# A change to a kernel

A Trainium2 kernel in raw Bass. Each change is traced through the code before it is run; then its result is given, and at the end why.

## The inputs

From the reference program:

~~~python
kernel_name = 'mk_seq_postln_d1_jaxref_r4_32d902'
_drawn_inputs = setup_inputs
def setup_inputs(seed: int=0):
    np.random.seed(seed)
    _w = jnp.asarray
    def _L0_attn_setup():
        import jax, jax.numpy as jnp
        import numpy as np
        B, N, D_IN, D_OUT, HEADS = (4, 1024, 256, 256, 16)
        D_HEAD = D_OUT // HEADS
        key = jax.random.key(seed)
        ks = jax.random.split(key, 5)
        x = jax.random.normal(ks[0], (B, N, D_IN), dtype=jnp.float32)
        s_in = 1.0 / np.sqrt(D_IN)
        s_out = 1.0 / np.sqrt(D_OUT)
        Wq = jax.random.normal(ks[1], (D_IN, D_OUT), dtype=jnp.float32) * s_in
        Wk = jax.random.normal(ks[2], (D_IN, D_OUT), dtype=jnp.float32) * s_in
        Wv = jax.random.normal(ks[3], (D_IN, D_OUT), dtype=jnp.float32) * s_in
        Wo = jax.random.normal(ks[4], (D_OUT, D_OUT), dtype=jnp.float32) * s_out
        bo = jnp.zeros((D_OUT,), dtype=jnp.float32)
        return {'x': x, 'Wq': Wq, 'Wk': Wk, 'Wv': Wv, 'Wo': Wo, 'bo': bo}
    _L0_attn_in = _L0_attn_setup()
    def _L0_ffn_setup():
        import jax, jax.numpy as jnp
        import numpy as np
        TOP_K = 2
        CAP_FACTOR = 1.25
        def _gelu(x):
            return 0.5 * x * (1.0 + jnp.tanh(jnp.sqrt(2.0 / jnp.pi) * (x + 0.044715 * x ** 3)))
        key = jax.random.key(seed)
        ks = jax.random.split(key, 6)
        B, S, D, F, E = (4, 512, 256, 1024, 8)
        return {'hidden_states': jax.random.normal(ks[0], (B, S, D), dtype=jnp.float32), 'wr': jax.random.normal(ks[1], (E, D), dtype=jnp.float32) * 0.02, 'w1': jax.random.normal(ks[2], (E, D, F), dtype=jnp.float32) * 0.02, 'b1': jnp.zeros((E, F), dtype=jnp.float32), 'w2': jax.random.normal(ks[3], (E, F, D), dtype=jnp.float32) * 0.02, 'b2': jnp.zeros((E, D), dtype=jnp.float32)}
    _L0_ffn_in = _L0_ffn_setup()
    _d = {'L0_attn_x': _L0_attn_in['x'], 'L0_attn_Wq': _L0_attn_in['Wq'], 'L0_attn_Wk': _L0_attn_in['Wk'], 'L0_attn_Wv': _L0_attn_in['Wv'], 'L0_attn_Wo': _L0_attn_in['Wo'], 'L0_attn_bo': _L0_attn_in['bo'], 'L0_ffn_wr': _L0_ffn_in['wr'], 'L0_ffn_w1': _L0_ffn_in['w1'], 'L0_ffn_b1': _L0_ffn_in['b1'], 'L0_ffn_w2': _L0_ffn_in['w2'], 'L0_ffn_b2': _L0_ffn_in['b2']}
    _x0 = _d['L0_attn_x']
    _d['L0_attn_x'] = jax.random.normal(jax.random.fold_in(jax.random.key(seed), 1), (16, 1024, 256), dtype=_x0.dtype)
    del _x0
    return _d
def setup_inputs(seed=0):
    import zlib
    import numpy as np
    out = dict(_drawn_inputs(seed))
    spreads = {'L0_attn_bo': (0.0, 0.1), 'L0_ffn_b1': (0.0, 0.306), 'L0_ffn_b2': (0.0, 0.1)}
    factors = {'L0_attn_Wq': 8.0, 'L0_attn_Wk': 8.0, 'L0_attn_Wv': 8.0, 'L0_attn_Wo': 8.0}
    for name, (base, spread) in spreads.items():
        noise = np.random.default_rng([zlib.crc32(name.encode()), seed]).standard_normal(out[name].shape)
        drawn = base * np.exp(spread * noise) if base else spread * noise
        out[name] = jnp.asarray(drawn.astype(out[name].dtype))
    for name, factor in factors.items():
        out[name] = (out[name] * factor).astype(out[name].dtype)
    return out
~~~

## The kernel

This version passes the check below. Parts that the changes do not touch are left out, as marked.

~~~python
import numpy as np
import concourse.bass as bass
from concourse import mybir
from contextlib import ExitStack
def build(nc, x, x_t, wq, wk, wv_t, wo, wo_t, bo, bo_t, wr_t, w1, b1_t, w2, b2, out):
    F = mybir.dt.float32
    R = mybir.dt.float32r
    I = mybir.dt.int32
    ALU = mybir.AluOpType
    ACT = mybir.ActivationFunctionType
    X = mybir.AxisListType.X
    NB, N, D = x.shape
    E, _, FF = w1.shape
    P = 128
    T = NB * N
    TILES = N // P
    PAIRS = TILES // 2
    DK = D // P
    FT = FF // P
    CAP = max(8, int(T * 2 // E * 1.25))
    SLOTS = E * CAP
    TCOLS = SLOTS // P
    BLK = 256
    UNITS = 4
    BT = BLK // P
    BLOCKS = CAP // BLK
    HEADS = 16
    CTX_SCALE = 1.0 / float(np.sqrt(D // HEADS)) / D
    EPS = 1e-5
    DROPPED = float(2 ** 23)
# ... lines 31 to 33 left out
    x1_dram = nc.dram_tensor("x1_rows", (T + BLK, D), F, kind="Internal").ap()
    EW = 4
    table_dram = nc.dram_tensor("slot_table", (SLOTS, EW), I, kind="Internal").ap()
# ... lines 37 to 39 left out
    table_rows = table_dram.rearrange("(p c) w -> p (c w)", p=P)
    outer = ExitStack()
    with outer:
        def sem(name):
            return outer.enter_context(nc.semaphore(name))
        def sems(name, n):
            return [sem(f"{name}{i}") for i in range(n)]
        apart = sem("apart")
        def wait_apart(eng, which, value):
            eng.wait_ge(which, value)
            eng.sem_inc(apart, 1)
        def keep(name, shape, dt=F):
            return outer.enter_context(nc.sbuf_tensor(name, shape, dt))
        ident = keep("ident", [P, P])
# ... lines 54 to 62 left out
        def load_expert(sp, e):
            sp.dma_start(w_raw[:, 0:W1].rearrange("p (k f) -> p k f", k=DK),
                         w1[e, :, :].rearrange("(k p) f -> p k f", p=P)).then_inc(w_loaded, 16)
            sp.dma_start(w_raw[:, W1:2 * W1].rearrange("p (k d) -> p k d", k=FT),
                         w2[e, :, :].rearrange("(k p) d -> p k d", p=P)).then_inc(w_loaded, 16)
        with ExitStack() as phase:
            def sb(name, shape, dt=F):
                return phase.enter_context(nc.sbuf_tensor(name, shape, dt))
            def ps(name, shape):
                return phase.enter_context(nc.psum_tensor(name, shape, F))
            DX = D + E
# ... lines 74 to 173 left out
            def batches(eng, body, peeled=1):
                for pair in range(peeled):
                    for u in range(2):
                        body(pair, u, pair == 0 and u == 0, False)
                with eng.Fori(peeled, NB // 2 - 1) as pair:
                    for u in range(2):
                        body(pair, u, False, False)
                for u in range(2):
                    body(NB // 2 - 1, u, False, u == 1)
            block_a = phase.enter_context(nc.Block())
            @block_a.sync
            def _(sp):
                def load_xt(b, k):
                    sp.dma_start(xt_raw[:, k * N:(k + 1) * N], xt_rows[b][:, k, :]).then_inc(xt_loaded, 16)
                def load_x(b, u, j):
                    two = slice(2 * j, 2 * j + 2)
                    sp.dma_start(x_raw[u][:, two, 0:D], x_rows[b].rearrange("p (t d) -> p t d", d=D)[:, two, :]).then_inc(x_loaded[u], 16)
                def column_chunks(w):
                    return w.rearrange("(k p) d -> p k d", p=P)
# ... lines 193 to 212 left out
                sp.wait_ge(pads_made, 2)
                sp.dma_start(table_rows, pad_entries[:, :, :].rearrange("p c w -> p (c w)")).then_inc(pads_stored, 16)
                for t in range(BT):
                    sp.dma_start(x1_dram[T + t * P:T + (t + 1) * P, :], zero_rows[:, :]).then_inc(pads_stored, 16)
                load_expert(sp, 0)
                sp.dma_start(b1_sb[:, :], b1_t).then_inc(bias_loaded, 16)
# ... lines 219 to 221 left out
                def rows_half(b, half):
                    return b.rearrange("p (t d) -> p t d", d=D)[:, half * TILES // 2:(half + 1) * TILES // 2, :]
                def store_alone(b, half):
                    sp.wait_ge(alone_done, 2 * b + half + 1)
                    sp.dma_start(rows_half(out_store[b], half), alone[:, half * TILES // 2:(half + 1) * TILES // 2, :]).then_inc(alone_stored, 16)
                def store_x1(b, u, half):
                    sp.wait_ge(x1_done, 2 * b + half + 1)
                    sp.dma_start(rows_half(x1_store[b], half), x1_sb[u][:, half * TILES // 2:(half + 1) * TILES // 2, 0:D]).then_inc(x1_stored[u], 16)
                def body(pair, u, x_left=True, xt_left=True, second=False):
                    b = pair * 2 + u
                    if x_left:
# ... lines 233 to 266 left out
            def _(pool):
                count = [0]
                def made(ins):
                    count[0] += 1
                    ins.then_inc(const_step, 1)
                    pool.wait_ge(const_step, count[0])
# ... lines 273 to 286 left out
                made(nc.gpsimd.tensor_copy(slot_next[:, :], slot_base[:, :]))
                made(nc.gpsimd.tensor_scalar(slot_end[:, :], slot_base[:, :], float(CAP), None, ALU.add))
                nc.gpsimd.memset(minus_half[:, :], -0.5).then_inc(consts_made, 1)
                nc.gpsimd.memset(zero_rows[:, :], 0.0).then_inc(pads_made, 1)
# ... lines 291 to 294 left out
                def norm_chain(b):
                    if not (isinstance(b, int) and b == 0):
                        pool.wait_ge(x1_done, 2 * b)
                    wait_apart(pool, mean_done, b + 1)
                    nc.gpsimd.tensor_scalar(rstd[:, :], mean_var[:, :, 1], EPS, None, ALU.add).then_inc(norm_step, 1)
                    pool.wait_ge(norm_step, 3 * b + 1)
                    nc.gpsimd.tensor_tensor(rstd[:, :], rstd[:, :], minus_half[:, :], ALU.pow).then_inc(norm_step, 1)
                    pool.wait_ge(norm_step, 3 * b + 2)
                    nc.gpsimd.tensor_tensor(nshift[:, :], mean_var[:, :, 0], rstd[:, :], ALU.mult).then_inc(norm_step, 1)
                    wait_apart(pool, norm_step, 3 * b + 3)
                    nc.gpsimd.tensor_scalar(nshift[:, :], nshift[:, :], -1.0, None, ALU.mult).then_inc(norm_ready, 1)
                def norm_again(b, u):
                    if not (isinstance(b, int) and b < 2):
                        pool.wait_ge(alone_done, 2 * b - 2)
                    nc.gpsimd.tensor_tensor(again[u][:, :], mean_var[:, :, 1], rstd[:, :], ALU.mult).then_inc(again_step, 1)
                    pool.wait_ge(again_step, 3 * b + 1)
                    nc.gpsimd.tensor_tensor(again[u][:, :], again[u][:, :], rstd[:, :], ALU.mult).then_inc(again_step, 1)
                    wait_apart(pool, again_step, 3 * b + 2)
                    nc.gpsimd.tensor_scalar(again[u][:, :], again[u][:, :], EPS, None, ALU.add).then_inc(again_step, 1)
                    pool.wait_ge(again_step, 3 * b + 3)
                    nc.gpsimd.tensor_tensor(again[u][:, :], again[u][:, :], minus_half[:, :], ALU.pow).then_inc(again_done, 1)
                def scatter(b, u):
                    wait_apart(pool, slots_ready, b + 1)
                    for t in range(TILES):
                        for c in range(2):
                            pool.indirect_dma_start(
                                out=table_dram, out_offset=bass.IndirectOffsetOnAxis(ap=where[u][:, c, t:t + 1], axis=0),
                                in_=entry[u][:, c, t, :], in_offset=None,
                                bounds_check=SLOTS - 1, oob_is_err=False).then_inc(entries_written[u], 16)
                pool.wait_ge(pads_stored, 16 * (1 + BT))
                def body(pair, u, first, last):
                    b = pair * 2 + u
                    if not first:
                        norm_chain(b - 1)
                        norm_again(b - 1, 1 - u)
                        scatter(b - 1, 1 - u)
                batches(pool, body, peeled=2)
                norm_chain(NB - 1)
                norm_again(NB - 1, 1)
                scatter(NB - 1, 1)
                for u in range(2):
                    pool.wait_ge(entries_written[u], 16 * 2 * TILES * (NB // 2))
            @block_a.scalar
            def _(act):
                def split_xt_hi(b, u, first=False):
                    act.wait_ge(xt_loaded, 32 * (b + 1))
                    if not first:
                        act.wait_ge(k_ready, PAIRS * (b - 1))
                    nc.scalar.activation(xt_hi[u], xt_raw[:, :], ACT.Copy).then_inc(xt_hi_done, 1)
                def k_softmax(b, u, o):
                    act.wait_ge(k_max_done, DK * b + o + 1)
                    nc.scalar.activation(k_exp[:, o, :], k_ps[:, :], ACT.Exp, bias=nk_max[:, u, o:o + 1],
                                         accum_out=zk[:, u, o:o + 1]).then_inc(k_exp_done, 1)
                def q_softmax(b, u, j, x_free=None):
                    act.wait_ge(q_max_done, PAIRS * b + j + 1)
                    for t in (2 * j, 2 * j + 1):
                        nc.scalar.activation(q_exp[u][:, t, :], q_ps[:, t % 2, 0:D], ACT.Exp,
                                             bias=nq_max[:, u, t:t + 1], accum_out=zq[:, u, t:t + 1]).then_inc(q_exp_done, 1)
                    if x_free is not None:
                        act.wait_ge(r_done, x_free)
                    nc.scalar.activation(x_raw[u][:, 2 * j:2 * j + 2, D:DX], q_ps[:, :, D:DX], ACT.Copy).then_inc(lx_done, 1)
                def normalize(b, u, half):
                    if half == 0:
                        act.wait_ge(norm_ready, b + 1)
                    for t in range(half * TILES // 2, (half + 1) * TILES // 2):
                        ins = nc.scalar.activation(x1_sb[u][:, t, 0:D], x1_sb[u][:, t, 0:D], ACT.Identity,
                                                   bias=nshift[:, t:t + 1], scale=rstd[:, t:t + 1])
                    ins.then_inc(x1_done, 1)
                def renormalize(b, u):
                    act.wait_ge(again_done, b + 1)
                    if not (isinstance(b, int) and b == 0):
                        act.wait_ge(alone_stored, 32 * b)
                    for half in range(2):
                        for t in range(half * TILES // 2, (half + 1) * TILES // 2):
                            ins = nc.scalar.activation(alone[:, t, :], x1_sb[u][:, t, 0:D], ACT.Copy, scale=again[u][:, t:t + 1])
                        ins.then_inc(alone_done, 1)
                def gate_exp(b):
                    act.wait_ge(gap_ready, b + 1)
                    nc.scalar.activation(gap_exp[:, :], gap[:, :], ACT.Exp).then_inc(gap_exp_done, 1)
# ... lines 374 to 380 left out
                def split_weights_hi(half):
                    if half == 0:
                        act.wait_ge(w_loaded, 32)
                        act.wait_ge(k_ready, PAIRS * NB)
                    nc.scalar.activation(w_hi[0][:, half * W1:(half + 1) * W1], w_raw[:, half * W1:(half + 1) * W1],
                                         ACT.Copy).then_inc(w_hi_done, 1)
                def body(pair, u, first, last):
                    b = pair * 2 + u
                    more = not last
                    split_next = not (isinstance(pair, int) and pair == NB // 2 - 1)
                    def kt_out(j):
                        act.wait_ge(kt_ready, PAIRS * b + j + 1)
                        if j >= 2:
                            act.wait_ge(kt_used, PAIRS * b + j - 1)
                        elif not first:
                            act.wait_ge(kt_used, PAIRS * b)
                        nc.scalar.activation(kt[:, j % 2, :], t_ps[:, j % 2, :], ACT.Copy).then_inc(kt_done, 1)
                    def qt(j):
                        act.wait_ge(qt_ready, PAIRS * b + j + 1)
                        if j >= 2:
                            act.wait_ge(o_ready, TILES * b + 2 * j - 2)
                        elif not first:
                            act.wait_ge(o_ready, TILES * b - 2 + 2 * j)
                        nc.scalar.activation(qt_hi[:, j % 2, :], t_ps[:, j % 2, :], ACT.Copy).then_inc(qt_hi_done, 1)
# ... lines 405 to 454 left out
            def _(dve):
                V = nc.vector
# ... lines 457 to 468 left out
                def split_xt_lo(b, u):
                    dve.wait_ge(xt_hi_done, b + 1)
                    V.tensor_tensor(xt_lo[u], xt_raw[:, :], xt_hi[u].bitcast(F), ALU.subtract).then_inc(xt_lo_done, 1)
# ... lines 472 to 478 left out
                def k_maximum(b, u, o):
                    dve.wait_ge(k_ready, PAIRS * b + 2 * o + 2)
                    V.reduce_max(nk_max[:, u, o:o + 1], k_ps[:, :], X, negate=True).then_inc(k_max_done, 1)
                def q_maximum(b, u, j):
                    dve.wait_ge(q_ready, PAIRS * b + j + 1)
                    V.reduce_max(nq_max[:, u, 2 * j:2 * j + 2], q_ps[:, :, 0:D], X, negate=True).then_inc(q_max_done, 1)
                for j in range(PAIRS):
                    if j == 1:
# ... lines 487 to 501 left out
                ROUTE_STEPS = 25
                def router(b, u, state):
                    logit = x1_sb[u][:, :, D:DX]
                    def step(ins):
                        ins.then_inc(route_step, 1)
                        state["k"] += 1
                        dve.wait_ge(route_step, ROUTE_STEPS * b + state["k"])
# ... lines 509 to 523 left out
                    def scale_gap():
                        dve.wait_ge(norm_ready, b + 1)
                        V.tensor_tensor(gap[:, :], gap[:, :], rstd[:, :], ALU.mult).then_inc(gap_ready, 1)
                    def ranked():
                        dve.wait_ge(rank_ready, b + 1)
                        step(V.tensor_tensor(slot[:, :, :], rank_ps, over_tiles(slot_next[:, :]), ALU.add))
                        V.tensor_tensor(slot_next[:, :], slot_next[:, :], total_ps, ALU.add)
                    def place():
                        step(V.tensor_tensor(late[:, :, :], slot[:, :, :], over_tiles(slot_end[:, :]), ALU.is_ge))
                        step(V.scalar_tensor_tensor(slot[:, :, :], late[:, :, :], DROPPED, slot[:, :, :], ALU.mult, ALU.add))
# ... lines 534 to 554 left out
                    def gates():
                        gate = entry[u][:, :, :, 2].bitcast(F)
                        dve.wait_ge(gap_exp_done, b + 1)
                        step(V.tensor_scalar(gate_sum[:, :], gap_exp[:, :], 1.0, None, ALU.add))
                        step(V.reciprocal(gate[:, 0, :], gate_sum[:, :]))
                        V.tensor_tensor(gate[:, 1, :], gap_exp[:, :], gate[:, 0, :], ALU.mult).then_inc(slots_ready, 1)
                        assert state["k"] == ROUTE_STEPS, state["k"]
                    return choose, scale_gap, ranked, place, address, gates
                def split_weights_lo(half):
                    part = slice(half * W1, (half + 1) * W1)
                    dve.wait_ge(w_hi_done, half + 1)
                    V.tensor_tensor(w_lo[0][:, part], w_raw[:, part], w_hi[0][:, part].bitcast(F), ALU.subtract).then_inc(w_split, 1)
                def statistics(b, u):
                    for t in range(TILES):
                        V.bn_stats(stats[:, t, :], x1_sb[u][:, t, 0:D]).then_inc(stats_done, 1)
                    if not (isinstance(b, int) and b == 0):
                        dve.wait_ge(again_done, b)
                    wait_apart(dve, stats_done, TILES * (b + 1))
                    for t in range(TILES):
                        ins = V.bn_aggr(mean_var[:, t, :], stats[:, t, :])
                    ins.then_inc(mean_done, 1)
                def body(pair, u, first, last):
                    b = pair * 2 + u
                    prev = pair if u == 1 else pair - 1
# ... lines 579 to 596 left out
                    dve.wait_ge(z_done, 3 * b + 2)
                    V.tensor_scalar(rzk[:, :], rzk[:, :], CTX_SCALE, None, ALU.mult).then_inc(z_done, 1)
                    if not first:
                        scale_gap()
# ... lines 601 to 620 left out
                    def qt(j):
                        dve.wait_ge(qt_hi_done, PAIRS * b + j + 1)
                        V.tensor_tensor(qt_lo[:, j % 2, :], t_ps[:, j % 2, :], qt_hi[:, j % 2, :].bitcast(F),
                                        ALU.subtract).then_inc(qt_lo_done, 1)
                    def residual(j):
                        if j == 0:
                            dve.wait_ge(lx_done, PAIRS * (b + 1))
                            if not (isinstance(pair, int) and pair == 0):
                                dve.wait_ge(x1_stored[u], 32 * pair)
                                dve.wait_ge(alone_done, 2 * b - 2)
                        for t in (2 * j, 2 * j + 1):
                            dve.wait_ge(o_ready, TILES * b + t + 1)
                            V.scalar_tensor_tensor(x1_sb[u][:, t, :], y_at[t % 2], rzq[:, t:t + 1], x_raw[u][:, t, :],
                                                   ALU.mult, ALU.add).then_inc(r_done, 1)
# ... lines 635 to 663 left out
                def plan_next(ins):
                    nonlocal steps
                    ins.then_inc(plan_step, 1)
                    steps += 1
                    dve.wait_ge(plan_step, steps)
# ... lines 669 to 680 left out
            def _(pe):
                def product(dst, a, b, start, stop):
                    nc.tensor.matmul(dst, a[0], b[0], start=start, stop=False)
                    nc.tensor.matmul(dst, a[0], b[1], start=False, stop=False)
                    return nc.tensor.matmul(dst, a[1], b[0], start=False, stop=stop)
# ... lines 686 to 690 left out
                def k_logits(b, u, j, start_of_all=False):
                    o, h = j // 2, j % 2
                    if h == 0 and not (start_of_all and o == 0):
                        pe.wait_ge(k_exp_done, DK * b + o)
                    for i in range(3 * DK):
                        k, part = i // 3, i % 3
                        w = (wk_hi, wk_hi, wk_lo)[part]
                        v = (xt_hi, xt_lo, xt_hi)[part][u]
                        ins = nc.tensor.matmul(k_ps[:, h * 512:(h + 1) * 512], w[:, k, o * P:(o + 1) * P],
                                               v[:, k * N + h * 512:k * N + (h + 1) * 512], start=(i == 0), stop=(i == 3 * DK - 1))
                    ins.then_inc(k_ready, 1)
                def q_logits(b, u, j, start_of_all=False):
                    if j == 0:
                        pe.wait_ge(xt_lo_done, b + 1)
                    if not (start_of_all and j == 0):
                        pe.wait_ge(lx_done, PAIRS * b + j)
                    for i in range(2):
                        t = 2 * j + i
                        for k in range(DK):
                            c = k * N + t * P
                            ins = product(q_ps[:, i, 0:DX], (xt_hi[u][:, c:c + P], xt_lo[u][:, c:c + P]),
                                          (wq_hi[:, k, :], wq_lo[:, k, :]), k == 0, k == DK - 1)
                    ins.then_inc(q_ready, 1)
                def rank(b):
                    pe.wait_ge(mask_ready, b + 1)
                    nc.tensor.matmul(total_ps, ones_r[:, :], mask_sum[:, :], start=True, stop=True)
                    nc.tensor.matmul(rank_ps, tri_r[:, :], mask_sum[:, :].rearrange("p (a e) -> p a e", a=1).broadcast_to([P, TILES, E]),
                                     start=True, stop=False)
                    for t in range(TILES - 1):
                        ins = nc.tensor.matmul(rank_ps[:, t + 1:TILES, :], ident_r[:, :],
                                               mask[:, t:t + 1, :].broadcast_to([P, TILES - 1 - t, E]),
                                               start=False, stop=(t == TILES - 2))
                    ins.then_inc(rank_ready, 1)
                def body(pair, u, first, last):
                    b = pair * 2 + u
                    more = not last
# ... lines 727 to 780 left out
                    def maps():
                        pe.wait_ge(g_lo_done, b + 1)
                        for o in range(DK):
                            for i in range(DK):
                                ins = product(m_ps[o], (g_hi[:, i, o * P:(o + 1) * P], g_lo[:, i, o * P:(o + 1) * P]),
                                              (wvo_hi[:, i, :], wvo_lo[:, i, :]), i == 0, i == DK - 1)
                        ins.then_inc(m_ready, 1)
                    def q_next(j):
                        if more:
                            q_logits(b + 1, 1 - u, j)
                    def k_next(j):
                        if more:
                            k_logits(b + 1, 1 - u, j)
# ... lines 794 to 833 left out
                for i in range(DK):
                    for o in range(DK):
                        ins = nc.tensor.matmul(m_ps[i], wv_in[:, o, i * P:(i + 1) * P], wo_in[:, o, :],
                                               start=(o == 0), stop=(o == DK - 1))
                ins.then_inc(wvo_ready, 1)
# ... lines 839 to 841 left out
        with ExitStack() as phase:
            def sb(name, shape, dt=F):
                return phase.enter_context(nc.sbuf_tensor(name, shape, dt))
            def ps(name, shape):
                return phase.enter_context(nc.psum_tensor(name, shape, F))
            w_hi[1] = sb("w_hi1", [P, 2 * DK * FF], R)
            w_lo[1] = sb("w_lo1", [P, 2 * DK * FF], R)
            table_in = sb("table_in", [P, TCOLS, EW], I)
            table = sb("table", [P, BT + TCOLS + 2 * BT, EW], I)
            pick_idx, base_idx, put_idx = (sb(f"{n}_idx", [P, BT], I) for n in ("pick", "base", "put"))
            gate = sb("gate", [P, BT, 2])
            part = sb("part", [P, BT])
# ... lines 854 to 856 left out
            sb("spare", [P, 32])
            rows = sb("rows", [P, BT, D])
            xt_hi, xt_lo = sb("bt_hi", [P, DK, BLK], R), sb("bt_lo", [P, DK, BLK], R)
            h_hi = sb("h_hi", [P, UNITS, 2 * BLK], R)
            h_lo = sb("h_lo", [P, UNITS, 2 * BLK], R)
            b2_sb = sb("b2_sb", [P, E * D])
            y_raw = sb("y_raw", [P, BT, D])
            y = sb("y", [P, BT, D])
            x1_next = sb("x1_next", [P, BT, D])
            base = sb("base", [P, BT, D])
            h_ps = ps("h_ps", [P, UNITS, 2 * BLK])
            y_ps = ps("y_ps", [P, BT, D])
            t_ps = ps("tb_ps", [P, 2 * BLK])
            table_loaded, table_padded = sem("table_loaded"), sem("table_padded")
            idx_ready, gathered = sem("idx_ready"), sem("gathered")
            put_done, put_ready = sem("put_done"), sem("put_ready")
            next_done, base_done, base_loaded = sem("next_done"), sem("base_done"), sem("base_loaded")
            var_done, root_done = sem("var_done"), sem("root_done")
            sum_step, pick_ready, base_ready, gate_ready = sem("sum_step"), sem("pick_ready"), sem("base_ready"), sem("gate_ready")
            xt_ready, bt_hi_done, bt_lo_done = sem("xt_ready"), sem("bt_hi_done"), sem("bt_lo_done")
            h_ready, gelu_done, h_hi_done, h_lo_done, h_used = (
                sem("h_ready"), sem("gelu_done"), sem("h_hi_done"), sem("h_lo_done"), sem("h_used"))
            y_raw_done, y_done, b2_loaded = sem("y_raw_done"), sem("y_done"), sem("b2_loaded")
            STEPS = 6
            block_b = phase.enter_context(nc.Block())
            def blocks_of(eng, e):
                return (eng.value_load(plan[0:1, bass.ds(e, 1)], min_val=5, max_val=BLOCKS),
                        eng.value_load(plan[0:1, bass.ds(e + E, 1)], min_val=0, max_val=(E - 1) * BLOCKS))
            def all_blocks(eng):
                return eng.value_load(plan[0:1, 2 * E:2 * E + 1], min_val=5 * E, max_val=E * BLOCKS)
            def experts(eng, body, between=None, first_body=None):
                with eng.Fori(0, E // 2) as half:
                    for eu in range(2):
                        if between is not None:
                            between(half, eu)
                        blocks, before = blocks_of(eng, half * 2 + eu)
                        if first_body is not None:
                            first_body(before, half * 2 + eu, eu)
                        with eng.Fori(0 if first_body is None else 1, blocks) as block:
                            body(before + block, half * 2 + eu, eu)
            def column(n, w):
                return table[:, bass.ds(n * BT, BT), w]
            @block_b.sync
            def _(sp):
                sp.dma_start(table_in[:, :, :].rearrange("p c w -> p (c w)"), table_rows).then_inc(table_loaded, 16)
                sp.dma_start(b2_sb[:, :], b2.rearrange("(a e) d -> a (e d)", a=1).broadcast_to([P, E * D])).then_inc(b2_loaded, 16)
                with sp.Fori(0, E - 1) as e:
                    sp.wait_ge(w_split, 2 + 8 * 2 * e)
                    load_expert(sp, e + 1)
            @block_b.gpsimd
            def _(pool):
                G = nc.gpsimd
                G.memset(table[:, 0:BT, :], 0).then_inc(table_padded, 1)
                G.memset(table[:, BT + TCOLS:, :], 0).then_inc(table_padded, 1)
                G.memset(minus_half[:, :], -0.5).then_inc(table_padded, 1)
                pool.wait_ge(table_padded, 3)
                for w in range(2):
                    G.iota(table[:, 0:BT, w], pattern=[[P, BT]], base=T, channel_multiplier=1).then_inc(table_padded, 1)
                    G.iota(table[:, BT + TCOLS:, w].rearrange("p (a t) -> p a t", t=BT), pattern=[[0, 2], [P, BT]], base=T, channel_multiplier=1).then_inc(table_padded, 1)
                pool.wait_ge(table_padded, 7)
                pool.wait_ge(table_loaded, 16)
                EC = CAP // P
                G.tensor_copy(table[:, BT:BT + EC, :], table_in[:, 0:EC, :]).then_inc(table_padded, 1)
                pool.wait_ge(table_padded, 8)
                def gather(n):
                    pool.wait_ge(next_done, n)
                    wait_apart(pool, pick_ready, n + 1)
                    for t in range(BT):
                        pool.indirect_dma_start(
                            out=rows[:, t, :], out_offset=None, in_=x1_dram,
                            in_offset=bass.IndirectOffsetOnAxis(ap=pick_idx[:, t:t + 1], axis=0)).then_inc(gathered, 16)
                def root(n):
                    pool.wait_ge(var_done, n + 1)
                    G.tensor_tensor(rstd[:, :], rstd[:, :], minus_half[:, :], ALU.pow).then_inc(root_done, 1)
                def take_up_sums(n):
                    pool.wait_ge(base_done, n + 1)
                    wait_apart(pool, base_ready, n + 1)
                    for t in range(BT):
                        pool.indirect_dma_start(
                            out=base[:, t, :], out_offset=None, in_=out_dram,
                            in_offset=bass.IndirectOffsetOnAxis(ap=base_idx[:, t:t + 1], axis=0),
                            bounds_check=T - 1, oob_is_err=False).then_inc(base_loaded, 16)
                def put(n):
                    wait_apart(pool, y_done, n + 1)
                    for t in range(BT):
                        pool.indirect_dma_start(
                            out=out_dram, out_offset=bass.IndirectOffsetOnAxis(ap=put_idx[:, t:t + 1], axis=0),
                            in_=y[:, t, :], in_offset=None,
                            bounds_check=T - 1, oob_is_err=False).then_inc(put_done, 16)
                G.tensor_copy(put_idx[:, :], table[:, 0:BT, 0]).then_inc(table_padded, 1)
                G.tensor_copy(pick_idx[:, :], table[:, BT:2 * BT, 0]).then_inc(pick_ready, 1)
                pool.wait_ge(y_raw_done, 1)
                wait_apart(pool, table_padded, 9)
                pool.indirect_dma_start(
                    out=out_dram, out_offset=bass.IndirectOffsetOnAxis(ap=put_idx[:, 0:1], axis=0),
                    in_=y_raw[:, 0, :], in_offset=None,
                    bounds_check=T - 1, oob_is_err=False).then_inc(put_done, 16)
                wait_apart(pool, pick_ready, 1)
                for t in range(BT):
                    pool.indirect_dma_start(
                        out=rows[:, t, :], out_offset=None, in_=x1_dram,
                        in_offset=bass.IndirectOffsetOnAxis(ap=pick_idx[:, t:t + 1], axis=0)).then_inc(gathered, 16)
                for e in range(1, E):
                    before = pool.value_load(plan[0:1, E + e:E + e + 1], min_val=5 * e, max_val=e * BLOCKS)
                    G.tensor_copy(table[:, bass.ds(before * BT + BT, EC), :],
                                  table_in[:, e * EC:(e + 1) * EC, :]).then_inc(table_padded, 1)
                    pool.wait_ge(table_padded, 9 + e)
                def first_body(n, e, eu):
                    gather(n + 1)
                    root(n)
                    put(n)
                    pool.wait_ge(put_done, 16 * BT * (n + 1) + 16)
                    take_up_sums(n)
                def body(n, e, eu):
                    gather(n + 1)
                    root(n)
                    take_up_sums(n)
                    put(n)
# ... lines 975 to 978 left out
                pool.wait_ge(put_done, 16 * BT * (total + 1) + 16)
                pool.wait_ge(gathered, 16 * BT * (total + 1))
            @block_b.scalar
            def _(act):
                def split_hi(n):
                    act.wait_ge(xt_ready, n + 1)
                    nc.scalar.activation(xt_hi[:, :, :].rearrange("p k n -> p (k n)"), t_ps[:, :], ACT.Copy).then_inc(bt_hi_done, 1)
                def lay_base(n):
                    act.wait_ge(sum_step, STEPS * n + 1)
                    act.wait_ge(next_done, n + 1)
                    nc.scalar.activation(base[:, :, :], x1_next[:, :, :], ACT.Copy).then_inc(base_done, 1)
                def keep_rows(n):
                    if not (isinstance(n, int) and n == 0):
                        act.wait_ge(base_done, n)
                    act.wait_ge(gathered, 16 * BT * (n + 1))
                    nc.scalar.activation(x1_next[:, :, :], rows[:, :, :], ACT.Copy).then_inc(next_done, 1)
                split_hi(0)
                keep_rows(0)
                def body(n, e, eu, late_base=0):
                    for g in range(UNITS):
                        wait_apart(act, h_ready, n * UNITS + g + 1)
                        for i in range(2):
                            half = h_ps[:, g, i * BLK:(i + 1) * BLK]
                            nc.scalar.activation(half, half, ACT.Gelu_apprx_tanh,
                                                 bias=b1_sb[:, bass.ds(e * FT + 2 * g + i, 1)]).then_inc(gelu_done, 1)
                        act.wait_ge(gelu_done, n * FT + 2 * g + 2)
                        nc.scalar.activation(h_hi[:, g, :], h_ps[:, g, :], ACT.Copy).then_inc(h_hi_done, 1)
                        if g == late_base:
                            lay_base(n)
                    split_hi(n + 1)
                    keep_rows(n + 1)
                with act.Fori(0, E // 2) as half:
                    for eu in range(2):
                        e = half * 2 + eu
                        blocks, before = blocks_of(act, e)
                        body(before, e, eu)
                        body(before + 1, e, eu, 2)
                        with act.Fori(2, blocks) as block:
                            body(before + block, e, eu)
            @block_b.vector
            def _(dve):
                V = nc.vector
                V.memset(base[:, :, :], 0.0)
                V.memset(y_raw[:, :, :], 0.0).then_inc(y_raw_done, 1)
                def split_lo(n):
                    dve.wait_ge(bt_hi_done, n + 1)
                    V.tensor_tensor(xt_lo[:, :, :].rearrange("p k n -> p (k n)"), t_ps[:, :],
                                    xt_hi[:, :, :].rearrange("p k n -> p (k n)").bitcast(F), ALU.subtract).then_inc(bt_lo_done, 1)
                def pick(n):
                    V.tensor_copy(pick_idx[:, :], column(n + 1, 0)).then_inc(pick_ready, 1)
                def gates(n):
                    V.tensor_copy(gate[:, :, :], table[:, bass.ds(n * BT, BT), 2:4].bitcast(F)).then_inc(gate_ready, 1)
                    dve.wait_ge(gate_ready, n + 1)
                    V.tensor_scalar(part[:, :], gate[:, :, 1], -1.0, 1.0, ALU.mult, ALU.add).then_inc(put_ready, 1)
                def add_up(n):
                    dve.wait_ge(y_raw_done, n + 1)
                    dve.wait_ge(put_ready, n + 1)
                    if not (isinstance(n, int) and n == 0):
                        dve.wait_ge(base_loaded, 16 * BT * n)
                    for t in range(BT):
                        ins = V.scalar_tensor_tensor(y_raw[:, t, :], y_raw[:, t, :], gate[:, t, 0:1], base[:, t, :],
                                                     ALU.mult, ALU.add)
                    ins.then_inc(sum_step, 1)
                def base_of(n):
                    V.tensor_copy(base_idx[:, :], column(n + 1, 1)).then_inc(base_ready, 1)
                def spread(n):
                    dve.wait_ge(sum_step, STEPS * n + 1)
                    for t in range(BT):
                        ins = V.bn_stats(stats[:, t, :], y_raw[:, t, :])
                    ins.then_inc(sum_step, 1)
                    wait_apart(dve, sum_step, STEPS * n + 2)
                    for t in range(BT):
                        ins = V.bn_aggr(mean_var[:, t, :], stats[:, t, :])
                    ins.then_inc(sum_step, 1)
                    dve.wait_ge(sum_step, STEPS * n + 3)
                    V.tensor_scalar(rstd[:, :], mean_var[:, :, 1], EPS, None, ALU.add).then_inc(var_done, 1)
                    V.tensor_tensor(mean[:, :], mean_var[:, :, 0], gate[:, :, 1], ALU.mult).then_inc(sum_step, 1)
                def factors(n):
                    dve.wait_ge(root_done, n + 1)
                    V.tensor_tensor(rstd[:, :], rstd[:, :], gate[:, :, 1], ALU.mult).then_inc(sum_step, 1)
                    dve.wait_ge(sum_step, STEPS * n + 5)
                    V.tensor_tensor(rstd[:, :], rstd[:, :], part[:, :], ALU.add).then_inc(sum_step, 1)
                def finish_rows(n):
                    dve.wait_ge(sum_step, STEPS * n + 6)
                    wait_apart(dve, put_done, 16 * BT * n + 16)
                    V.tensor_copy(put_idx[:, :], column(n, 0))
                    for t in range(BT):
                        ins = V.tensor_scalar(y[:, t, :], y_raw[:, t, :], mean[:, t:t + 1], rstd[:, t:t + 1], ALU.subtract, ALU.mult)
                    ins.then_inc(y_done, 1)
                split_lo(0)
                dve.wait_ge(b2_loaded, 16)
                dve.wait_ge(table_padded, 9 + E - 1)
                pick(1)
                gates(0)
                CH = 2 * DK * FF // 8
                def body(n, e, eu, turn=None, split=False):
                    late = turn == 1
                    if not late:
# ... lines 1077 to 1079 left out
                    for g in range(UNITS):
                        dve.wait_ge(h_hi_done, n * UNITS + g + 1)
                        V.tensor_tensor(h_lo[:, g, :], h_ps[:, g, :], h_hi[:, g, :].bitcast(F), ALU.subtract).then_inc(h_lo_done, 1)
                        if late and g == 1:
                            add_up(n)
# ... lines 1085 to 1102 left out
                    wait_apart(dve, h_used, (n + 1) * UNITS)
                    V.tensor_tensor(y_raw[:, :, :], y_ps[:, :, :],
                                    b2_sb[:, bass.ds(e * D, D)].rearrange("p (a d) -> p a d", a=1).broadcast_to([P, BT, D]),
                                    ALU.add).then_inc(y_raw_done, 1)
                def expert(half, eu, last):
                    e = half * 2 + eu
                    blocks, before = blocks_of(dve, e)
                    for turn in range(4):
                        body(before + turn, e, eu, turn, not last)
                    with dve.Fori(4, blocks) as block:
                        body(before + block, e, eu)
# ... lines 1114 to 1116 left out
                expert(E // 2 - 1, 0, False)
                expert(E // 2 - 1, 1, True)
                total = all_blocks(dve)
                add_up(total)
                spread(total)
                factors(total)
                finish_rows(total)
            @block_b.tensor
            def _(pe):
                def transpose_rows(n):
                    pe.wait_ge(gathered, 16 * BT * (n + 1))
                    for k in range(DK):
                        for t in range(BT):
                            c = k * BLK + t * P
                            ins = nc.tensor.transpose(t_ps[:, c:c + P], rows[:, t, k * P:(k + 1) * P], ident[:, :])
                    ins.then_inc(xt_ready, 1)
                transpose_rows(0)
                def between(half, eu):
                    wait_apart(pe, w_split, 2 + 16 * (half * 2 + eu))
                def body(n, e, eu):
                    def up(g):
                        if g == 0:
                            pe.wait_ge(bt_lo_done, n + 1)
                        for f in (2 * g, 2 * g + 1):
                            for i in range(3 * DK):
                                k, part = i // 3, i % 3
                                w = (w_hi, w_hi, w_lo)[part][eu]
                                v = (xt_hi, xt_lo, xt_hi)[part]
                                c = k * FF + f * P
                                ins = nc.tensor.matmul(h_ps[:, g, (f % 2) * BLK:(f % 2 + 1) * BLK], w[:, c:c + P], v[:, k, :],
                                                       start=(i == 0), stop=(i == 3 * DK - 1))
                        ins.then_inc(h_ready, 1)
                    def down(g):
                        pe.wait_ge(h_lo_done, n * UNITS + g + 1)
                        if g == 0:
                            pe.wait_ge(y_raw_done, n + 1)
                        for f in (2 * g, 2 * g + 1):
                            c = W1 + f * D
                            for t in range(BT):
                                h = (f % 2) * BLK + t * P
                                for part in range(3):
                                    w = (w_hi, w_hi, w_lo)[part][eu]
                                    v = (h_hi, h_lo, h_hi)[part]
                                    ins = nc.tensor.matmul(y_ps[:, t, :], v[:, g, h:h + P], w[:, c:c + D],
                                                           start=(f == 0 and t == 0 and part == 0),
                                                           stop=(f == FT - 1 and t == BT - 1 and part == 2),
                                                           skip_group_check=True)
                        ins.then_inc(h_used, 1)
                    up(0)
                    up(1)
                    up(2)
                    up(3)
                    down(0)
                    transpose_rows(n + 1)
                    down(1)
                    down(2)
                    down(3)
                experts(pe, body, between)
def kernel(L0_attn_x, L0_attn_Wq, L0_attn_Wk, L0_attn_Wv, L0_attn_Wo, L0_attn_bo,
# ... lines 1176 to 1179 left out
    NB, N, D = x.shape
    P, TILES = 128, N // 128
    E, FF = L0_ffn_b1.shape
# ... lines 1183 to 1194 left out
    args = [nc.dram_tensor(f"in_{n}", a.shape, mybir.dt.from_np(a.dtype), kind="ExternalInput").ap() for n, a in arrays.items()]
    out = nc.dram_tensor("out", (NB, N, D), mybir.dt.float32, kind="ExternalOutput").ap()
# ... lines 1197 to 1200 left out
~~~

## The check

Each version is built for the chip and then run in the instruction-level simulator with its race detector on. The run must end, and the outputs must be finite and agree with the reference within bounds. A version can fail by a data race, a semaphore race, a deadlock, NaN or inf, wrong values, a read of memory that it has not written, or a refusal by the build. The simulator fills memory that was never written with NaN and refuses most reads of bytes that still belong to an earlier tile. The race detector takes semaphore waits and drains, with what follows from them, as order. Queue order serves between TensorE's matmuls and transposes, except in the row-tile case below; on another engine it does not order a compute instruction's write after an earlier compute instruction's read, whatever the distance. It also counts as data races, when nothing orders them, two engines on one PSUM bank and 32-partition quadrant, reads included; two matmuls from different row tiles of one tiling mode into one bank and quadrant; and two Pool instructions in which different Q7 cores both read or both write the same 16 partitions, the cores being counted from each operand's start partition. A wait on an engine's compute instruction covers its earlier compute instructions. Most reads of SBUF or PSUM bytes last written under another tensor's name are refused, padding included.

## Change 1, to the kernel above

~~~diff
--- before.py
+++ after.py
@@ -313,9 +313,9 @@
                     nc.gpsimd.tensor_scalar(again[u][:, :], again[u][:, :], EPS, None, ALU.add).then_inc(again_step, 1)
                     pool.wait_ge(again_step, 3 * b + 3)
                     nc.gpsimd.tensor_tensor(again[u][:, :], again[u][:, :], minus_half[:, :], ALU.pow).then_inc(again_done, 1)
-                def scatter(b, u):
+                def scatter(b, u, tiles=range(TILES)):
                     wait_apart(pool, slots_ready, b + 1)
-                    for t in range(TILES):
+                    for t in tiles:
                         for c in range(2):
                             pool.indirect_dma_start(
                                 out=table_dram, out_offset=bass.IndirectOffsetOnAxis(ap=where[u][:, c, t:t + 1], axis=0),
@@ -327,10 +327,11 @@
                     if not first:
                         norm_chain(b - 1)
                         norm_again(b - 1, 1 - u)
-                        scatter(b - 1, 1 - u)
+                        scatter(b - 1, 1 - u, range(TILES - 1 if last else TILES))
                 batches(pool, body, peeled=2)
                 norm_chain(NB - 1)
                 norm_again(NB - 1, 1)
+                scatter(NB - 2, 0, [TILES - 1])
                 scatter(NB - 1, 1)
                 for u in range(2):
                     pool.wait_ge(entries_written[u], 16 * 2 * TILES * (NB // 2))
@@ -867,7 +868,7 @@
             h_ps = ps("h_ps", [P, UNITS, 2 * BLK])
             y_ps = ps("y_ps", [P, BT, D])
             t_ps = ps("tb_ps", [P, 2 * BLK])
-            table_loaded, table_padded = sem("table_loaded"), sem("table_padded")
+            table_loaded, tables_loaded, table_padded = sem("table_loaded"), sem("tables_loaded"), sem("table_padded")
             idx_ready, gathered = sem("idx_ready"), sem("gathered")
             put_done, put_ready = sem("put_done"), sem("put_ready")
             next_done, base_done, base_loaded = sem("next_done"), sem("base_done"), sem("base_loaded")
@@ -878,6 +879,8 @@
                 sem("h_ready"), sem("gelu_done"), sem("h_hi_done"), sem("h_lo_done"), sem("h_used"))
             y_raw_done, y_done, b2_loaded = sem("y_raw_done"), sem("y_done"), sem("b2_loaded")
             STEPS = 6
+            WARM = 24
+            EC = CAP // P
             block_b = phase.enter_context(nc.Block())
             def blocks_of(eng, e):
                 return (eng.value_load(plan[0:1, bass.ds(e, 1)], min_val=5, max_val=BLOCKS),
@@ -898,7 +901,10 @@
                 return table[:, bass.ds(n * BT, BT), w]
             @block_b.sync
             def _(sp):
-                sp.dma_start(table_in[:, :, :].rearrange("p c w -> p (c w)"), table_rows).then_inc(table_loaded, 16)
+                flat_table = table_in[:, :, :].rearrange("p c w -> p (c w)")
+                first = EC * EW
+                sp.dma_start(flat_table[:, 0:first], table_rows[:, 0:first]).then_inc(table_loaded, 16)
+                sp.dma_start(flat_table[:, first:], table_rows[:, first:]).then_inc(tables_loaded, 16)
                 sp.dma_start(b2_sb[:, :], b2.rearrange("(a e) d -> a (e d)", a=1).broadcast_to([P, E * D])).then_inc(b2_loaded, 16)
                 with sp.Fori(0, E - 1) as e:
                     sp.wait_ge(w_split, 2 + 8 * 2 * e)
@@ -906,6 +912,11 @@
             @block_b.gpsimd
             def _(pool):
                 G = nc.gpsimd
+                pool.wait_ge(table_loaded, 16)
+                for t in range(BT):
+                    pool.indirect_dma_start(
+                        out=rows[:, t, :], out_offset=None, in_=x1_dram,
+                        in_offset=bass.IndirectOffsetOnAxis(ap=table_in[:, t, 0:1], axis=0)).then_inc(gathered, 16)
                 G.memset(table[:, 0:BT, :], 0).then_inc(table_padded, 1)
                 G.memset(table[:, BT + TCOLS:, :], 0).then_inc(table_padded, 1)
                 G.memset(minus_half[:, :], -0.5).then_inc(table_padded, 1)
@@ -914,13 +925,11 @@
                     G.iota(table[:, 0:BT, w], pattern=[[P, BT]], base=T, channel_multiplier=1).then_inc(table_padded, 1)
                     G.iota(table[:, BT + TCOLS:, w].rearrange("p (a t) -> p a t", t=BT), pattern=[[0, 2], [P, BT]], base=T, channel_multiplier=1).then_inc(table_padded, 1)
                 pool.wait_ge(table_padded, 7)
-                pool.wait_ge(table_loaded, 16)
-                EC = CAP // P
                 G.tensor_copy(table[:, BT:BT + EC, :], table_in[:, 0:EC, :]).then_inc(table_padded, 1)
                 pool.wait_ge(table_padded, 8)
                 def gather(n):
                     pool.wait_ge(next_done, n)
-                    wait_apart(pool, pick_ready, n + 1)
+                    wait_apart(pool, pick_ready, n)
                     for t in range(BT):
                         pool.indirect_dma_start(
                             out=rows[:, t, :], out_offset=None, in_=x1_dram,
@@ -944,18 +953,13 @@
                             in_=y[:, t, :], in_offset=None,
                             bounds_check=T - 1, oob_is_err=False).then_inc(put_done, 16)
                 G.tensor_copy(put_idx[:, :], table[:, 0:BT, 0]).then_inc(table_padded, 1)
-                G.tensor_copy(pick_idx[:, :], table[:, BT:2 * BT, 0]).then_inc(pick_ready, 1)
                 pool.wait_ge(y_raw_done, 1)
                 wait_apart(pool, table_padded, 9)
                 pool.indirect_dma_start(
                     out=out_dram, out_offset=bass.IndirectOffsetOnAxis(ap=put_idx[:, 0:1], axis=0),
                     in_=y_raw[:, 0, :], in_offset=None,
                     bounds_check=T - 1, oob_is_err=False).then_inc(put_done, 16)
-                wait_apart(pool, pick_ready, 1)
-                for t in range(BT):
-                    pool.indirect_dma_start(
-                        out=rows[:, t, :], out_offset=None, in_=x1_dram,
-                        in_offset=bass.IndirectOffsetOnAxis(ap=pick_idx[:, t:t + 1], axis=0)).then_inc(gathered, 16)
+                pool.wait_ge(tables_loaded, 16)
                 for e in range(1, E):
                     before = pool.value_load(plan[0:1, E + e:E + e + 1], min_val=5 * e, max_val=e * BLOCKS)
                     G.tensor_copy(table[:, bass.ds(before * BT + BT, EC), :],
@@ -1130,6 +1134,8 @@
                             c = k * BLK + t * P
                             ins = nc.tensor.transpose(t_ps[:, c:c + P], rows[:, t, k * P:(k + 1) * P], ident[:, :])
                     ins.then_inc(xt_ready, 1)
+                for i in range(WARM):
+                    nc.tensor.matmul(h_ps[:, 0, 0:P], ident[:, :], ident[:, :], start=True, stop=True)
                 transpose_rows(0)
                 def between(half, eu):
                     wait_apart(pe, w_split, 2 + 16 * (half * 2 + eu))
~~~

### Trace

1. The diff, hunk by hunk.
 - `scatter` gains `tiles`. It touches `where`, `entry`, `table_dram` and `entries_written[u]`.
 - The Pool body with `last` scatters TILES-1 tiles, and `scatter(NB - 2, 0, [TILES - 1])` follows the last norm chain.
 - A new semaphore `tables_loaded`; new constants `WARM = 24` and `EC`, the latter moved to block scope.
 - The load of `table_in` becomes two DMAs split at `EC * EW`.
 - The first gather into `rows` moves to the head of Pool's block B, with indices from `table_in[:, t, 0:1]`.
 - The old `table_loaded` wait is moved; `gather(n)` waits `pick_ready` at n instead of n + 1.
 - Pool's copy into `pick_idx` and its wait are removed; a `tables_loaded` wait precedes the copies of experts 1 to 7.
 - PE gets 24 matmuls of `ident` into `h_ps[:, 0, 0:P]`.

2. Sizes. NB = 16, N = 1024, T = 16384, E = 8. 2T // 8 = 4096, and times 1.25 gives CAP = 5120. EC = 40, SLOTS = 40960, TCOLS = 320, BT = 2, TILES = 8.

3. Scatter trips. `batches(pool, body, peeled=2)` runs pairs 0 and 1 in Python, pairs 2 to 6 in the loop with `last` False, then pair 7. Pair 7, u = 0 scatters batch 13 whole. Pair 7, u = 1 has b = 15 and `last` True, so it scatters batch 14 on buffer 0, tiles 0 to 6. After `norm_chain(15)` and `norm_again(15, 1)`, tile 7 of batch 14 goes out, then all of batch 15 on buffer 1. `last` is a Python bool in every call, so `range(TILES - 1 if last else TILES)` is static.

4. Are the counts kept? Buffer 0 serves 8 batches of 16 DMAs: 8 * 16 * 16 = 2048. The final wait asks 16 * 2 * 8 * 8 = 2048. The last batch gives 14 + 2 DMAs, so the total agrees.

5. Could `where[0]` or `entry[0]` be overwritten before the delayed tile 7 reads them? Their next user would be batch 16, which does not exist; batch 15 writes buffer 1. The delayed call repeats `wait_apart(pool, slots_ready, 15)`, already met. Closed.

6. Could the delay form a cycle? `norm_chain(15)` needs `x1_done` 30 and `mean_done` 16; `norm_again(15, 1)` needs `alone_done` 28. A DVE reuse wait for buffer 0 could concern at most batch 12, whose DMAs are all issued earlier. The exact wait in `address` is left out. Of Pool's increments the printed `statistics(15)` waits only for `again_done` 15, which `norm_again(14, 0)` gives before either scatter. No cycle in the printed lines.

7. Does the earlier `norm_chain(15)` now overwrite `rstd` under a reader? The body for b = 15 still issues `wait_apart(pool, slots_ready, 15)` before that chain, since seven tiles remain in it. Batch 14's routing is finished by then, as before.

8. The split load. The first DMA writes flat columns 0 to 159, which are table columns 0 to 39; the second writes 160 to 1279. Together they cover 1280 = 320 * 4 with no overlap. Each has its own semaphore and each waiter asks 16, so no shared count can mix the two. The scatters into `table_dram` were waited in full by Pool before block A ends.

9. Who reads `table_in`? The moved gather reads columns 0 and 1; the copy of expert 0 reads 0 to 39. Both follow `pool.wait_ge(table_loaded, 16)`. The loop over e from 1 reads columns 40 to 319 and follows `pool.wait_ge(tables_loaded, 16)`. Each read is of bytes written under the name `table_in`. A full 16 means that the data has landed, by the Trainium skill's page "DMA: Bandwidth & Descriptors".

10. Does the first gather get the same rows? The old index was `table[:, BT:2 * BT, 0]`, copied from `table_in[:, 0:2, 0]`. The new one takes `table_in[:, t, 0:1]` for t = 0, 1: the same int32 words as a [128, 1] index, the same form as `where[u][:, c, t:t + 1]`. Nobody writes columns 0 and 1 again, so the index bytes have no write after read.

11. Is `x1_dram` complete for the earlier gather? Between the old and the new place stood waits only on `table_padded`, `y_raw_done` and `pick_ready`. None comes from the x1 stores, so the order of those stores cannot have come from them. The pad rows are covered by Pool's `pads_stored` wait in block A. The lines ending SP's block A are left out, but this change removes no edge from them.

12. The gather count. The head issues two DMAs, `gathered` = 32, which `transpose_rows(0)` and `keep_rows(0)` await. `gather(1)` makes 64, and the final wait is 32 * (total + 1), the prefix plus total gathers. Unchanged.

13. `pick_ready`. Pool's increment is gone, so the DVE's `pick(1)` makes it 1, and `gather(1)` now waits 1. The k-th `pick` gives k, and `gather(k)` waits k. The middle trip n = 20 calls `gather(21)` and waits 21 instead of 22, against a supply also one lower. Could `gather(1)` read `pick_idx` unwritten? No: one increment exists only after `pick(1)`. The later calls of `pick` sit in left-out DVE lines; their number is not altered.

14. `rows` reuse: `gather(1)` waits `next_done` 1. ACT issues `split_hi(0)`, which waits for `xt_ready` 1 and thus PE's transposes, before `keep_rows(0)`. So both readers of `rows` are covered before the overwrite.

15. `table_padded`: memsets 3, iotas 4 give 7, expert 0's copy 8, `put_idx` 9, then 9 + e up to 16. DVE asks 9 + 7 = 16. The `pick_idx` copy incremented only `pick_ready`, so nothing is missing here. The oob put needs `put_idx` and `y_raw`, and its waits for both remain.

16. Deadlock at Pool's head? SP issues both table DMAs before any `w_split` wait. PE and ACT need only `gathered` 32, and DVE raises `y_raw_done` unconditionally. All progress.

17. The warm matmuls. `ident` is fp32 [128, 128], kept since phase A and fully used by transposes; output is 128 fp32 columns, 512 bytes of one 2 KiB bank, so the operands are legal. Could they collide with another engine on bank 0 of `h_ps`? ACT touches it only after `h_ready`, raised after `up(0)` on PE; DVE comes later still, after `h_hi_done`. Queue order serves between the 24 writes and `up(0)`, all full-array. Each warm group is closed, and `up(0)` begins with `start=(i == 0)`, which by the Trainium skill's PSUM page overwrites and clears the bank's bits. Nothing of them reaches a value.

18. Space and names: no tensor is added, one semaphore is. `EC` is defined before both closures use it. The total of semaphores cannot be formed from the printed lines; growth is one.

19. Weighing. No fault was found. The riskiest new access is the early gather indexed from `table_in[:, t, 0:1]`; `pool.wait_ge(table_loaded, 16)` closes it. The shifted `pick_ready` count matches the removed increment. The forecast is that the version passes, with small doubt left by the hidden DVE lines.

Verdict before the run: it passes the check (chance of passing: 90 in 100).

### Result

The version failed with a data race.

~~~text
RaceCondition: Single-core race (core 0)
WRITE(y_raw) without proper synchronization with prior op READ(y_raw) that updates put_done to 16, but this WRITE only waited on put_done >= 0. The prior op is SDMA packets on SWDGE queue 0 (qPoolDynamic) engines 0,1,2,3,4,5,6,7,8,9,10,11,12,13,14,15 (#258 on engine 0).
Prior Instruction I-4663 :  PL DMACopy out=[dt.float32@out_set:[[256, 16384], [1, 256]]] in=[dt.float32@y_raw_set:[[512, 128], [1, 256]], dt.int32@put_idx_set:[[2, 128], [1, 1]], R[Pool_val_16383_4661]] queue=qPoolDynamic mode=Copy oob_is_err=False cce_op=AluOpType.bypass single_packet=False ant_dge_precooked=False  update:S[put_done]+=16
Current Instruction I-5663 : DVE TensorScalarPtr wait:S[base_loaded]>=R[DVE_tmp_5660] out=[dt.float32@y_raw_set:[[512, 128], [1, 256]]] in=[dt.float32@y_raw_set:[[512, 128], [1, 256]], dt.float32@gate_set:[[4, 128], [1, 1]], dt.float32@base_set:[[512, 128], [1, 256]]] op0=AluOpType.mult reverse0=False op1=AluOpType.add reverse1=False apply_transpose=False is_tensor_scalar_addr=False is_scalar_tensor_tensor=True is_tensor_tensor_scan=False negate_second_output=False 
~~~

## Trying a fix

The prior operation is Pool's out-of-range put, which reads `y_raw[:, 0, :]` and raises `put_done` to 16. The current one is the DVE's `scalar_tensor_tensor` in `add_up`, likely called for n = 0 from the left-out `if not late` lines. Its waits there ask `y_raw_done` 1, `put_ready` 1 and `base_loaded` 0. None covers the put. Formerly the first gather followed the put in the same rings, so its writes came after the put's reads; `gathered` 32, `xt_ready`, `bt_hi_done` and `split_lo(0)` carried that to the DVE. Moving the gather to Pool's head cut this order. `table_padded` 16 shows only that the put was issued. The DVE must await `put_done` 16 before its first body; waiting there keeps the early gather. `put_idx` is already guarded by `finish_rows`.

~~~diff
--- before.py
+++ after.py
@@ -1073,4 +1073,5 @@
                 dve.wait_ge(b2_loaded, 16)
                 dve.wait_ge(table_padded, 9 + E - 1)
+                dve.wait_ge(put_done, 16)
                 pick(1)
                 gates(0)
~~~

The full 16 means that the put has read `y_raw`, and every later DVE write follows that wait. The put needs only the early `y_raw_done` and `table_padded` 9, so no cycle forms. The next increment of `put_done` comes from `put(0)`, behind `y_done` 1, which the DVE raises after this wait; hence no semaphore race. No count or space changes. Another edge lost with the gather's move may still hide in left-out lines, but the printed ones show none. Chance of passing: 88 in 100.

The patched version passed the check.

The run confirms that awaiting `put_done` 16 cures the fault for the check; the patched version was not run on a chip. The early gather stays. The wait also holds `pick(1)` and `gates(0)`, which need no order after the put, so their overlap with it is given up. "Before its first body" is not the one place: a wait at the head of `add_up(0)`, whose call is guessed from left-out lines, would also order the write.

## Why change 1 failed

The deciding rule is the one in the Trainium skill's page "DMA: Bandwidth & Descriptors": in one queue of one SDMA engine, a later completion guarantees that earlier descriptors have finished reading. Only the gathers' place behind the put protected the DVE's write.

By the code, a chip's output would not be harmed (not run): the put's indices start at T against `bounds_check=T - 1`, so its rows are dropped, and `add_up(0)` writes zeros over zeros for finite gates.

On a chip. Only the checker objects to this; by the code and the pages no harm to the result on a chip follows (not run).

The trace in hindsight. Step 15 holds in its counts and in what it says of the put's waits, but it stopped short. It looked at the put only as a reader of `put_idx` and `y_raw` and closed with "its waits for both remain". That covers the writes before the read, but not the next write after it. Step 11 listed the waits between the old and new gather places, yet asked only what they had ordered for `x1_dram`. It left out that the put's DMA itself stood there. Step 12 found `gathered` unchanged in count, but the same value 32 no longer stood behind the put. The forecast of step 19 was wrong: it looked for the risk in the early gather's index, and not in the order that the gather's old place had given.

The printed code pointed to the gap, though the call of `add_up(0)` itself is in left-out lines. The wait `wait_apart(dve, put_done, 16 * BT * n + 16)` is in `finish_rows`, after `spread` has waited for `add_up`'s `sum_step`. The next gathers, from `gather(1)`, are awaited by PE only in `transpose_rows(n + 1)` after `down(0)`; in the printed lines of the body the DVE hears of that through `h_used`, which it awaits at the end of the body. The patched version takes the put's own semaphore before that body begins.

To carry over. When a DMA is moved ahead of another on the same queue, check whether its completion semaphore was what proved the other one's reads finished, and follow each source buffer of the DMA left behind to its next write.
